# Attention score stabilisation and causal masking: shorter running-max range, and diagonal blocks zeroed after the exponential

A Trainium2 kernel in raw Bass, reviewed for correctness before it was run.

## The reference

~~~python
import numpy as np
import jax
import jax.numpy as jnp
def _softmax(x, axis=-1):
    return jax.nn.softmax(x, axis=axis)
def _gelu(x):
    return jax.nn.gelu(x, approximate=True)
def _silu(x):
    return jax.nn.silu(x)
def _sigmoid(x):
    return jax.nn.sigmoid(x)
def _layernorm(x, axis=-1, eps=1e-05):
    m = jnp.mean(x, axis=axis, keepdims=True)
    v = jnp.var(x, axis=axis, keepdims=True)
    return (x - m) / jnp.sqrt(v + eps)
def _scatter_add(tgt, idx, src, axis=0):
    return tgt.at[idx].add(src)
def _segment_sum(src, seg, n):
    return jax.ops.segment_sum(src, seg, n)
kernel_name = 'mk_adaln_d1_jaxref_r4_cea15e'
def setup_inputs(seed: int=0):
    np.random.seed(seed)
    _w = jnp.asarray
    def _L0_attn_setup():
        import math
        import jax, jax.numpy as jnp
        import numpy as np
        B, T, D_MODEL = (4, 256, 256)
        N_HEADS = 16
        HEAD_DIM = D_MODEL // N_HEADS
        TOP_K = 64
        def _scatter_last(base, idx, vals):
            d = base.shape[-1]
            k = idx.shape[-1]
            fb = base.reshape(-1, d)
            fi = idx.reshape(-1, k)
            fv = vals.reshape(-1, k)
            rows = jnp.arange(fb.shape[0])[:, None]
            return fb.at[rows, fi].set(fv).reshape(base.shape)
        def _sparsify_last_dim_topk(x, keep_k):
            if keep_k >= x.shape[-1]:
                return x
            _, idx = jax.lax.top_k(jnp.abs(x), keep_k)
            vals = jnp.take_along_axis(x, idx, axis=-1)
            return _scatter_last(jnp.zeros_like(x), idx, vals)
        def _forward(x, wq, wk, wv, wo):
            Bx, Tx, C = x.shape
            k_keep = min(TOP_K, Tx)
            feature_keep = min(HEAD_DIM, max(1, math.ceil(HEAD_DIM * (k_keep / Tx))))
            def proj(w):
                y = jnp.einsum('btc,dc->btd', x, w)
                return y.reshape(Bx, Tx, N_HEADS, HEAD_DIM).transpose(0, 2, 1, 3)
            q = _sparsify_last_dim_topk(proj(wq), feature_keep)
            k = _sparsify_last_dim_topk(proj(wk), feature_keep)
            v = _sparsify_last_dim_topk(proj(wv), feature_keep)
            scores = jnp.einsum('bhqd,bhkd->bhqk', q, k) / math.sqrt(HEAD_DIM)
            causal = jnp.triu(jnp.ones((Tx, Tx), dtype=bool), k=1)
            neg_inf = jnp.float32(-jnp.inf)
            scores = jnp.where(causal[None, None], neg_inf, scores)
            topk_vals, topk_idx = jax.lax.top_k(scores, k_keep)
            sparse_scores = _scatter_last(jnp.full_like(scores, neg_inf), topk_idx, topk_vals)
            attn = jax.nn.softmax(sparse_scores, axis=-1)
            out = jnp.einsum('bhqk,bhkd->bhqd', attn, v)
            out = out.transpose(0, 2, 1, 3).reshape(Bx, Tx, C)
            return jnp.einsum('btc,dc->btd', out, wo)
        key = jax.random.key(seed)
        kx, kq, kk, kv, ko = jax.random.split(key, 5)
        scale = 0.02
        x = jax.random.normal(kx, (B, T, D_MODEL), dtype=jnp.float32)
        wq = jax.random.normal(kq, (D_MODEL, D_MODEL), dtype=jnp.float32) * scale
        wk = jax.random.normal(kk, (D_MODEL, D_MODEL), dtype=jnp.float32) * scale
        wv = jax.random.normal(kv, (D_MODEL, D_MODEL), dtype=jnp.float32) * scale
        wo = jax.random.normal(ko, (D_MODEL, D_MODEL), dtype=jnp.float32) * scale
        return {'x': x, 'wq': wq, 'wk': wk, 'wv': wv, 'wo': wo}
    _L0_attn_in = _L0_attn_setup()
    def _L0_ffn_setup():
        import jax, jax.numpy as jnp
        import numpy as np
        B, S, HID, DFF, E, K = (4, 512, 256, 1024, 8, 512)
        key = jax.random.key(seed)
        ks = jax.random.split(key, 4)
        sc_h = 1.0 / np.sqrt(HID)
        sc_f = 1.0 / np.sqrt(DFF)
        return {'x': jax.random.normal(ks[0], (B, S, HID), jnp.float32), 'router_w': jax.random.normal(ks[1], (HID, E), jnp.float32) * sc_h, 'router_b': jnp.zeros((E,), jnp.float32), 'w1': jax.random.normal(ks[2], (E, HID, DFF), jnp.float32) * sc_h, 'b1': jnp.zeros((E, DFF), jnp.float32), 'w2': jax.random.normal(ks[3], (E, DFF, HID), jnp.float32) * sc_f, 'b2': jnp.zeros((E, HID), jnp.float32)}
    _L0_ffn_in = _L0_ffn_setup()
    _L0_c = _w((lambda *s: np.random.randn(*s).astype(np.float32) * 0.05)(4, 256))
    _L0_wmod = _w((lambda *s: np.random.randn(*s).astype(np.float32) * 0.05)(256, 6 * 256) * 256 ** (-0.5))
    _d = {'L0_attn_x': _L0_attn_in['x'], 'L0_attn_wq': _L0_attn_in['wq'], 'L0_attn_wk': _L0_attn_in['wk'], 'L0_attn_wv': _L0_attn_in['wv'], 'L0_attn_wo': _L0_attn_in['wo'], 'L0_ffn_router_w': _L0_ffn_in['router_w'], 'L0_ffn_router_b': _L0_ffn_in['router_b'], 'L0_ffn_w1': _L0_ffn_in['w1'], 'L0_ffn_b1': _L0_ffn_in['b1'], 'L0_ffn_w2': _L0_ffn_in['w2'], 'L0_ffn_b2': _L0_ffn_in['b2'], 'L0_c': _L0_c, 'L0_wmod': _L0_wmod}
    _x0 = _d['L0_attn_x']
    _d['L0_attn_x'] = jax.random.normal(jax.random.fold_in(jax.random.key(seed), 1), (4, 1024, 256), dtype=_x0.dtype)
    del _x0
    return _d
def reference(L0_attn_x, L0_attn_wq, L0_attn_wk, L0_attn_wv, L0_attn_wo, L0_ffn_router_w, L0_ffn_router_b, L0_ffn_w1, L0_ffn_b1, L0_ffn_w2, L0_ffn_b2, L0_c, L0_wmod):
    def _L0_attn_ref(x, wq, wk, wv, wo):
        import math
        import jax, jax.numpy as jnp
        import numpy as np
        B, T, D_MODEL = (4, 256, 256)
        N_HEADS = 16
        HEAD_DIM = D_MODEL // N_HEADS
        TOP_K = 64
        def _scatter_last(base, idx, vals):
            d = base.shape[-1]
            k = idx.shape[-1]
            fb = base.reshape(-1, d)
            fi = idx.reshape(-1, k)
            fv = vals.reshape(-1, k)
            rows = jnp.arange(fb.shape[0])[:, None]
            return fb.at[rows, fi].set(fv).reshape(base.shape)
        def _sparsify_last_dim_topk(x, keep_k):
            if keep_k >= x.shape[-1]:
                return x
            _, idx = jax.lax.top_k(jnp.abs(x), keep_k)
            vals = jnp.take_along_axis(x, idx, axis=-1)
            return _scatter_last(jnp.zeros_like(x), idx, vals)
        def _forward(x, wq, wk, wv, wo):
            Bx, Tx, C = x.shape
            k_keep = min(TOP_K, Tx)
            feature_keep = min(HEAD_DIM, max(1, math.ceil(HEAD_DIM * (k_keep / Tx))))
            def proj(w):
                y = jnp.einsum('btc,dc->btd', x, w)
                return y.reshape(Bx, Tx, N_HEADS, HEAD_DIM).transpose(0, 2, 1, 3)
            q = _sparsify_last_dim_topk(proj(wq), feature_keep)
            k = _sparsify_last_dim_topk(proj(wk), feature_keep)
            v = _sparsify_last_dim_topk(proj(wv), feature_keep)
            scores = jnp.einsum('bhqd,bhkd->bhqk', q, k) / math.sqrt(HEAD_DIM)
            causal = jnp.triu(jnp.ones((Tx, Tx), dtype=bool), k=1)
            neg_inf = jnp.float32(-jnp.inf)
            scores = jnp.where(causal[None, None], neg_inf, scores)
            topk_vals, topk_idx = jax.lax.top_k(scores, k_keep)
            sparse_scores = _scatter_last(jnp.full_like(scores, neg_inf), topk_idx, topk_vals)
            attn = jax.nn.softmax(sparse_scores, axis=-1)
            out = jnp.einsum('bhqk,bhkd->bhqd', attn, v)
            out = out.transpose(0, 2, 1, 3).reshape(Bx, Tx, C)
            return jnp.einsum('btc,dc->btd', out, wo)
        return _forward(x, wq, wk, wv, wo)
    def _L0_ffn_ref(x, router_w, router_b, w1, b1, w2, b2):
        import jax, jax.numpy as jnp
        import numpy as np
        B, S, HID, DFF, E, K = (4, 512, 256, 1024, 8, 512)
        b, s, h = x.shape
        xf = x.reshape(-1, h)
        logits = xf @ router_w + router_b
        scores = jax.nn.softmax(logits, axis=-1)
        G, idx = jax.lax.top_k(scores.T, K)
        toks = xf[idx]
        h1 = jax.nn.relu(jnp.einsum('ekh,ehf->ekf', toks, w1) + b1[:, None, :])
        eo = jnp.einsum('ekf,efh->ekh', h1, w2) + b2[:, None, :]
        contrib = (eo * G[..., None]).reshape(-1, h)
        y = jnp.zeros_like(xf).at[idx.reshape(-1)].add(contrib)
        return y.reshape(b, s, h)
    x = L0_attn_x
    mod = (_silu(L0_c) @ L0_wmod).reshape(L0_c.shape[0], 6, 1, -1)
    sa, ca, ga, sb, cb, gb = (mod[:, 0], mod[:, 1], mod[:, 2], mod[:, 3], mod[:, 4], mod[:, 5])
    ga = (2 * (ga >= 0) - 1) * jnp.maximum(jnp.abs(ga), 0.25)
    gb = (2 * (gb >= 0) - 1) * jnp.maximum(jnp.abs(gb), 0.25)
    h = _layernorm(x, axis=-1) * (1 + ca) + sa
    x = x + ga * _L0_attn_ref(h, L0_attn_wq, L0_attn_wk, L0_attn_wv, L0_attn_wo)
    h = _layernorm(x, axis=-1) * (1 + cb) + sb
    x = x + gb * _L0_ffn_ref(h, L0_ffn_router_w, L0_ffn_router_b, L0_ffn_w1, L0_ffn_b1, L0_ffn_w2, L0_ffn_b2)
    return x
_drawn_inputs = setup_inputs
def setup_inputs(seed=0):
    import zlib
    import numpy as np
    out = dict(_drawn_inputs(seed))
    spreads = {'L0_ffn_router_b': (0.0, 0.8), 'L0_ffn_b1': (0.0, 0.8), 'L0_ffn_b2': (0.0, 0.8)}
    factors = {'L0_attn_wq': 8.0, 'L0_attn_wk': 8.0, 'L0_attn_wv': 8.0, 'L0_attn_wo': 8.0}
    for name, (base, spread) in spreads.items():
        noise = np.random.default_rng([zlib.crc32(name.encode()), seed]).standard_normal(out[name].shape)
        drawn = base * np.exp(spread * noise) if base else spread * noise
        out[name] = jnp.asarray(drawn.astype(out[name].dtype))
    for name, factor in factors.items():
        out[name] = (out[name] * factor).astype(out[name].dtype)
    return out
~~~

## The kernel before

This version passed the check below.

Parts that the change does not touch are left out, as marked.

~~~python
from contextlib import ExitStack
import concourse.bass as bass
from concourse import mybir
ALU = mybir.AluOpType
ACT = mybir.ActivationFunctionType
AX = mybir.AxisListType
F32 = mybir.dt.float32
BF16 = mybir.dt.bfloat16
I32 = mybir.dt.int32
U32 = mybir.dt.uint32
P = 128
B, T, D = 4, 1024, 256
N = B * T
NT = T // P
NTALL = N // P
KD = D // P
NH, HD = 16, 16
HG = 4
NG = NH // HG
TOPK = 64
E, DFF, CAP = 8, 1024, 512
FO = DFF // P
CC = CAP // P
ROW = D + E
BIG = 1.0e30
TAKEN = -3.0e38
EPS = 1e-5
def build_kernel(nc, x, wq, wk, wv, wo, router_w, router_b, w1, b1, w2, b2, c, wmod, out):
    with ExitStack() as ctx:
        def sb(name, shape, dt=F32):
            return ctx.enter_context(nc.sbuf_tensor(name, shape, dt))
        def sem(name):
            return ctx.enter_context(nc.semaphore(name))
        out_rows = out.rearrange("b t d -> (b t) d")
        h_table = nc.dram_tensor("h_table", [N, ROW], F32, kind="Internal").ap()
        gb_table = nc.dram_tensor("gb_table", [B, D], F32, kind="Internal").ap()
        ps = ctx.enter_context(nc.psum_tensor("ps", [P, 8, 512], F32))
# ... lines 38 to 58 left out
        def sba(name, shape, dt=F32):
            return att.enter_context(nc.sbuf_tensor(name, shape, dt))
# ... lines 61 to 76 left out
        def sf(name, shape, dt=F32):
            return fst.enter_context(nc.sbuf_tensor(name, shape, dt))
        PB = 4
# ... lines 80 to 96 left out
        y_one2 = sf("y_one2", [P, 3 * NH, HD], BF16)
        x_in = sf("x_in", [P, 4, D])
        h_t = sf("h_t", [P, KD, 512])
        o_t = sf("o_t", [P, KD, T])
        qk = sf("qk", [P, NT, 2 * NH, HD])
        vv = sf("vv", [P, 2, NT, NH, HD + 1])
        k_st = sf("k_st", [P, 2, NT, HG, 2, HD])
        q_st = sf("q_st", [P, 2, NT, HG, 2, HD])
        o_tok = sf("o_tok", [P, NT, NH, HD])
        mx = sf("mx", [P, 512])
        qm = sf("qm", [P, 2, 512], BF16)
        k_far = sf("k_far", [P, T], BF16)
        k_max = sf("k_max", [P, 1])
        k_max1 = sf("k_max1", [P, 1])
        over = sf("over", [P, P], BF16)
        k_not = sf("k_not", [P, T], BF16)
        minus1 = sf("minus1", [P, 1], BF16)
        left = sf("left", [P, T], BF16)
        kd = sf("kd", [P, 2, T])
        ks = sf("ks", [P, 2, P])
# ... lines 117 to 141 left out
        c_sb, c_sig, g_row, g_row2 = (o_t[0:B, 0, i * D:(i + 1) * D] for i in range(4))
        wo_ga = sf("wo_ga", [P, KD, D])
        bc = sf("bc", [P, 2 * D])
        logit = sf("logit", [P, NT, E])
        l_max = sf("l_max", [P, NT])
        onesz = sf("onesz", [P, HG, P], BF16)
        sgn = sf("sgn", [P, 1])
        identb = sf("identb", [P, P], BF16)
        take = sf("take", [P, P], BF16)
        late = sf("late", [P, P], BF16)
        upto = sf("upto", [P, P], BF16)
        tie = sf("tie", [P, P])
        thr_w = sf("thr_w", [P, P])
        back = sf("back", [P, P], BF16)
        part_r = sf("part_r", [P, P])
        partner = sf("partner", [P, P], BF16)
        kinds = sf("kinds", [P, P], BF16)
        TINY = 1e-30
        FAR = 2.0 ** 60
# ... lines 161 to 174 left out
        f_x0 = [sem("f_x0_0"), sem("f_x0_1")]
        f_cexp, f_wt, f_n0 = sem("f_cexp"), sem("f_wt"), sem("f_n0")
        f_pr, f_out, f_var2, f_rstd2 = (sem(n) for n in ("f_pr", "f_out", "f_var2", "f_rstd2"))
        UNITS = (((1, 128, 384), (3, 384, 128)), ((0, 0, 512),), ((2, 256, 256), (6, 768, 256)), ((4, 512, 512),),
                 ((0, 512, 512),), ((1, 512, 512),), ((2, 512, 512),), ((3, 512, 512),), ((5, 640, 384), (7, 896, 128)))
        NU = len(UNITS)
        GA = B * NG
        FIRST = (1, 4)
        ring_at, m_at, pv_at = {}, {}, {}
        DIAG = (2, 3, 8)
        def tri_of(gi, u):
            return len(DIAG) * gi + DIAG.index(u) + 1
        def buf(u):
            q = ring_at[u] % 3
            return ps[:, 2 * q:2 * q + 2, :]
        def full_of(u):
            return f_full[ring_at[u] % 3], ring_at[u] // 3 + 1
        def free_of(u):
            return f_free[ring_at[u] % 3], ring_at[u] // 3 + 1
        def heads(g):
# ... lines 195 to 203 left out
        LAST = B - 1
# ... lines 205 to 217 left out
        with nc.Block() as blk:
            @blk.tensor
            def _(pe):
# ... lines 221 to 248 left out
                def other_mod():
                    u = ("MT",)
                    begin(u)
                    pe.wait_ge(s_mload2, 16)
                    mod_cols(buf(u)[:, 0, :], 2, 6).then_inc(full_of(u)[0], 1)
                def mod_as_rows():
                    u = ("MR",)
                    begin(u)
                    for bank, lo, n in ((0, 3 * D, 2 * D), (1, 5 * D, D)):
                        for k in range(KD):
                            m = pe.matmul(buf(u)[0:B, bank, 0:n], c_t[:, k, :], wmod_sb[:, k, lo:lo + n],
                                          start=k == 0, stop=k == KD - 1)
                    m.then_inc(full_of(u)[0], 1)
                def turn_w(i):
                    u = ("WT", i)
                    begin(u)
                    for w in ((0, 1), (2,))[i]:
                        pe.wait_ge(s_wload[w], 16)
                        for k in range(KD):
                            for h in range(KD):
                                m = pe.transpose(buf(u)[:, w % 2, k * D + h * P:k * D + (h + 1) * P],
                                                 w_nat[:, w, h, k * P:(k + 1) * P], ident[:, :])
                    m.then_inc(full_of(u)[0], 1)
                def turn_x(b, half):
                    u = ("T", b, half)
                    begin(u)
                    for t in range(4 * half, 4 * half + 4):
                        pe.wait_ge(f_xhat, NT * b + t + 1)
                        for k in range(KD):
                            m = pe.transpose(buf(u)[:, k, (t % 4) * P:(t % 4 + 1) * P], x_in[:, t % 4, k * P:(k + 1) * P], ident[:, :])
                    m.then_inc(full_of(u)[0], 1)
                def project(b, t):
                    u = ("Y", b, t)
# ... lines 282 to 284 left out
                    for bank, lo, n in ((0, 0, 2 * D), (1, 2 * D, D)):
                        if b == 0 and t == 0:
                            pe.wait_ge(f_wt, 2 + bank)
                        for k in range(KD):
                            m = pe.matmul(buf(u)[:, bank, 0:n], src[:, k, (t % 4) * P:(t % 4 + 1) * P], w_t[:, k, lo:lo + n],
                                          start=k == 0, stop=k == KD - 1)
                    m.then_inc(full_of(u)[0], 1)
                def rows(kind, n):
                    k = (kind, n)
# ... lines 294 to 301 left out
                def zero_rank(n):
# ... lines 303 to 306 left out
                    pe.matmul(o, kinds[:, :], k_not[:, 0:P], start=False, stop=False)
                    pe.matmul(o, identb[:, :], back[:, :], start=False, stop=True).then_inc(f_mfull, 1)
                def own_key(n):
                    m_begin(("D", n))
                    pe.wait_ge(f_kp, n + 1 if n == 0 else n + 2)
                    for h in range(HG):
                        m = pe.matmul(ps[:, 7, h * P:(h + 1) * P], k_one[:, h, :], kb[:, :], start=True, stop=True)
                    m.then_inc(f_mfull, 1)
                def lost(n):
                    m_begin(("W", n))
                    pe.wait_ge(f_uq, n + 1 if n == 0 else n + 2)
                    for h in range(HG):
                        o = ps[:, 7, h * P:(h + 1) * P]
# ... lines 320 to 322 left out
                def scores(gi, u):
                    par = gi % 2
                    if u == 0:
                        pe.wait_ge(f_kp, gi + 2)
                        pe.wait_ge(f_uq, gi + 2)
                    if gi == 0 and u == 2:
                        mod_as_rows()
                    for a in range(2):
                        begin(("S", gi, u, a))
                    lo = 0
                    for i, t0, w in UNITS[u]:
                        early = t0 < 512
                        diag = early and t0 == P * i
                        last = (i, t0, w) == UNITS[u][-1]
                        for h in range(HG):
                            r = slice(32 * h, 32 * h + 32)
                            o = buf(("S", gi, u, h // 2))[:, h % 2, lo:lo + w]
                            key = ks[r, par, :] if i == 0 else kd[r, par, P * i:P * i + P]
                            m = pe.matmul(o, key, qx[r, par, t0:t0 + w], start=True, stop=not early)
                            if h % 2 and last and not early:
                                m.then_inc(full_of(("S", gi, u, h // 2))[0], 1)
                        for h in range(HG * early):
                            r = slice(32 * h, 32 * h + 32)
                            o = buf(("S", gi, u, h // 2))[:, h % 2, lo:lo + w]
                            m = pe.matmul(o, over[r, :], qm[r, par, t0:t0 + w], start=False, stop=not diag)
                            if h % 2 and last and not diag:
                                m.then_inc(full_of(("S", gi, u, h // 2))[0], 1)
                        for h in range(HG * diag):
                            o = buf(("S", gi, u, h // 2))[:, h % 2, lo:lo + P]
                            m = pe.matmul(o, identb[:, :], late[:, :], start=False, stop=True)
                            if h % 2 and last:
                                m.then_inc(full_of(("S", gi, u, h // 2))[0], 1)
                        lo += w
                def chosen(gi, c, a):
                    u = ("Z", gi, c, a)
                    if a == 0 and c == 0:
                        pe.wait_ge(f_wk, gi + 1)
                        m_drained(("W", gi))
                    begin(u)
# ... lines 362 to 364 left out
                    if c == 0:
                        for h in (2 * a, 2 * a + 1):
                            m = pe.matmul(buf(u)[:, h % 2, 0:P], take[:, :], neg_in[:, h, :], start=False, stop=True)
                    m.then_inc(full_of(u)[0], 1)
                def values(gi, u, i, c, lo, t0, w, first=False):
                    o = t0 - 512 * c
                    for h in range(HG):
                        m = pe.matmul(ps[32 * h:32 * h + HD + 1, 6, o:o + w], vv[:, (gi // NG) % 2, i, HG * (gi % NG) + h, :],
                                      p_of(gi, u)[:, h, lo:lo + w], start=first, stop=False, skip_group_check=True)
                    return m
                def pv(gi, u):
                    c = 0 if u < 3 else 1
                    if u in (3, 8):
                        pe.wait_ge(f_tri, tri_of(gi, u))
                    for a in range(2):
                        if u in FIRST:
                            pe.wait_ge(*free_of(("Z", gi, c, a)))
                        elif u not in (3, 8):
                            pe.wait_ge(*free_of(("S", gi, u, a)))
                    if gi == 0 and u == 0:
                        pe.wait_ge(f_n0, 1)
                    if u in (0, 3) and 2 * gi + c:
                        pe.wait_ge(f_osb, 2 * gi + c)
                    if u == 0:
                        values(gi, 0, 1, 0, 0, 128, 384, first=True)
                        m = values(gi, 0, 3, 0, 384, 384, 128)
                    elif u == 1:
                        values(gi, 1, 0, 0, 0, 0, 128)
# ... lines 393 to 399 left out
                        m = values(gi, u, UNITS[u][0][0], 1, 0, 512, 512, first=u == 3)
                    if u == 2:
                        pe.drain().then_inc(f_O, 1)
                        return
                    m.then_inc(f_pv, 1)
                    pv_at[gi, u] = len(pv_at) + 1
                    if u == 8:
                        pe.drain().then_inc(f_O, 1)
                def pv_late(gi):
                    pe.wait_ge(f_tri, tri_of(gi, 2))
                    values(gi, 2, 6, 1, 256, 768, 256).then_inc(f_pv, 1)
                    pv_at[gi, 2] = len(pv_at) + 1
                def turn_back(gi, c):
                    m_begin(("O", gi, c))
                    pe.wait_ge(f_osb, 2 * gi + c + 1)
                    for q in range(4):
                        m = pe.transpose(ps[:, 7, q * P:(q + 1) * P], o_sb[:, q * P:(q + 1) * P], ident[:, :])
                    m.then_inc(f_mfull, 1)
                def weights_o(b):
# ... lines 419 to 424 left out
                def spread_mod(b):
                    m_begin(("BC", b))
                    pe.matmul(ps[:, 7, :], pick_b[:, :], mod_rows[:, 0:2 * D], start=True, stop=True).then_inc(f_mfull, 1)
                def turn_o(b, half):
                    u = ("OT", b, half)
                    begin(u)
                    pe.wait_ge(f_otok, 2 * b + half + 1)
                    for t in range(4 * half, 4 * half + 4):
                        for k in range(KD):
                            m = pe.transpose(buf(u)[:, k, (t % 4) * P:(t % 4 + 1) * P],
                                             o_tok[:, t].rearrange("p h d -> p (h d)")[:, k * P:(k + 1) * P], ident[:, :])
                    m.then_inc(full_of(u)[0], 1)
                def project_o(b, half):
                    u = ("P", b, half)
                    begin(u)
                    pe.wait_ge(*free_of(("OT", b, half)))
                    m_drained(("WO", b))
                    for t in range(4 * half, 4 * half + 4):
                        for k in range(KD):
                            m = pe.matmul(buf(u)[:, (t % 4) // 2, (t % 2) * D:(t % 2 + 1) * D], o_t[:, k, t * P:(t + 1) * P],
                                          wo_t[:, k, :], start=k == 0, stop=k == KD - 1)
                    m.then_inc(full_of(u)[0], 1)
                def turn_h(b, half):
                    u = ("HT", b, half)
                    begin(u)
                    for t in range(4 * half, 4 * half + 4):
                        pe.wait_ge(f_h2, NT * b + t + 1)
                        for k in range(KD):
                            m = pe.transpose(buf(u)[:, k, (t % 4) * P:(t % 4 + 1) * P], xr[:, t, k * P:(k + 1) * P], ident[:, :])
                    m.then_inc(full_of(u)[0], 1)
                def logits(b, hs):
                    m_begin(("L", b, hs))
                    for t in tiles_of(hs):
                        if t % 4 == 0:
                            pe.wait_ge(*free_of(("HT", b, t // 4)))
                        lo = ps[:, 7, t * E:(t + 1) * E]
                        for k in range(KD):
                            m = pe.matmul(lo, o_t[:, k, t * P:(t + 1) * P], rw_sb[:, k, :], start=k == 0, stop=k == KD - 1)
                    m.then_inc(f_mfull, 1)
                def flags():
                    m_begin(("F",))
                    pe.wait_ge(f_good, 1)
                    pe.matmul(ps[0:1, 7, 0:5], ones_f[:, 0:1], good[:, :], start=True, stop=True).then_inc(f_mfull, 1)
                turn_c()
                first_mod()
# ... lines 470 to 634 left out
            def _(pool):
# ... lines 636 to 648 left out
                        pool.wait_ge(f_mfull, m_at["Q1", n - 2] + 1)
                    else:
                        pool.wait_ge(f_stage, 4)
                    for dst, lo in ((k_st, NH), (q_st, 0)):
                        for s in range(2):
                            m = pool.tensor_copy(dst[:, n % 2, :, :, s, :], qk[:, :, lo + HG * g:lo + HG * g + HG, :])
                        m.then_inc(f_stage, 1)
                def tri(gi, u):
                    for a in range(2):
                        pool.wait_ge(*free_of(("S", gi, u, a)))
                    lo = 0
                    for i, t0, w in UNITS[u]:
                        if t0 == P * i and t0 >= 512:
                            p = p_of(gi, u)[:, :, lo:lo + P]
                            m = pool.affine_select(p, p, [[0, HG], [1, P]], ALU.is_ge, 0.0, base=0, channel_multiplier=-1)
                        lo += w
                    m.then_inc(f_tri, 1)
                def keep(b, t):
                    pool.wait_ge(f_one, NT * b + t + 1)
                    pool.wait_ge(*free_of(("Y", b, t)))
                    if b and t == 0:
                        pool.drain()
# ... lines 671 to 682 left out
                          allow_small_or_imprecise_dtypes=True)
                pool.iota(iota_lo[:, :], [[1, 32]], base=0, channel_multiplier=0,
                          allow_small_or_imprecise_dtypes=True)
                pool.iota(iota_hi[:, :], [[1, 16]], base=0, channel_multiplier=0,
                          allow_small_or_imprecise_dtypes=True)
                pool.iota(p_col[:, :], [[0, 1]], base=0, channel_multiplier=1,
                          allow_small_or_imprecise_dtypes=True)
                pool.iota(tile_no[:, :], [[P, NTALL]], base=0, channel_multiplier=0,
                          allow_small_or_imprecise_dtypes=True)
                pool.memset(late[:, :], 0.0)
                pool.memset(over[:, :], -(1.0 - 2.0 ** -7))
                pool.memset(upto[:, :], 1.0)
                pool.memset(tie[:, :], 0.0)
                pool.memset(part_r[:, :], 0.0)
                pool.memset(y_hi[:, :], 0.0)
                pool.memset(y_lo[:, :], 1.0)
                pool.memset(y_most[:, :], 0.0)
                pool.memset(n_lo[:, :], 1.0)
                pool.memset(z_lo[:, :, :], 1.0)
                pool.memset(vv[:, :, :, :, HD:HD + 1], 1.0)
                first_rstd(0, 0)
                pool.iota(thr_w[:, :], [[1, P]], base=1024 + 1 - TOPK, channel_multiplier=0,
                          allow_small_or_imprecise_dtypes=True)
                pool.iota(back[:, :], [[1, P]], base=-P, channel_multiplier=0,
                          allow_small_or_imprecise_dtypes=True)
                pool.tensor_copy(identb[:, :], ident[:, :])
                pool.drain()
                pool.affine_select(late[:, :], late[:, :], [[1, P]], ALU.is_ge, -BIG, base=0, channel_multiplier=-1)
                pool.affine_select(upto[:, :], upto[:, :], [[1, P]], ALU.is_ge, 0.0, base=0, channel_multiplier=-1)
                pool.affine_select(tie[:, :], tie[:, :], [[1, P]], ALU.is_ge, TINY, base=0, channel_multiplier=-1)
                for h in range(HG):
                    lo = 32 * h
                    pool.affine_select(part_r[:, lo + HD:lo + 32], part_r[:, lo + HD:lo + 32], [[-1, HD]],
                                       ALU.not_equal, 1.0, base=-lo, channel_multiplier=1)
                    pool.affine_select(part_r[:, lo:lo + HD], part_r[:, lo:lo + HD], [[-1, HD]],
                                       ALU.not_equal, 1.0, base=-lo - HD, channel_multiplier=1)
                pool.drain().then_inc(f_const, 1)
# ... lines 720 to 726 left out
                for gi in range(GA):
# ... lines 728 to 730 left out
                    t0 = 4 * (g - 1)
                    if gi == 0:
                        stage(1)
                    if g == 1 and post:
                        second_rstd(b - 1, (0, 1))
                    if g == 0 and pre:
                        first_rstd(b + 1, 0)
                    if tiles:
                        keep(b + 1, t0)
                    tri(gi, 2)
                    tri(gi, 3)
                    if g == 0 or g == 3 and pre:
                        stage(gi + 2)
                    if tiles:
                        keep(b + 1, t0 + 1)
                    if g == 1 and pre:
                        first_rstd(b + 1, 1)
                    if tiles:
                        keep(b + 1, t0 + 2)
# ... lines 750 to 761 left out
            def _(act):
                def take_w(i):
                    act.wait_ge(*full_of(("WT", i)))
                    for w in ((0, 1), (2,))[i]:
                        act.activation(w_t[:, :, w * D:(w + 1) * D],
                                       buf(("WT", i))[:, w % 2, :].rearrange("p (k d) -> p k d", k=KD), ACT.Copy).then_inc(f_wt, 1)
                    act.drain().then_inc(free_of(("WT", i))[0], 1)
                def take_mod_cols():
                    act.wait_ge(*full_of(("MT",)))
                    act.activation(mod_t[:, 2:6, :, :], buf(("MT",))[:, 0, 0:4 * KD * B].rearrange(
                        "p (j k b) -> p j k b", j=4, k=KD), ACT.Copy).then_inc(free_of(("MT",))[0], 1)
                def take_mod_rows():
                    act.wait_ge(*full_of(("MR",)))
                    act.activation(mod_rows[:, 0:2 * D], buf(("MR",))[0:B, 0, :], ACT.Copy)
                    act.activation(g_row, buf(("MR",))[0:B, 1, 0:D], ACT.Copy).then_inc(free_of(("MR",))[0], 1)
                    act.drain().then_inc(f_mraw, 1)
                def stage_half(half):
# ... lines 779 to 784 left out
                def evict_y(b, t):
                    u = ("Y", b, t)
                    i = NT * b + t
                    act.wait_ge(*full_of(u))
                    y = buf(u).rearrange("p a b -> p (a b)")[:, 0:3 * D]
                    y_abs, y_val, y_one = y_of(b, t)
# ... lines 791 to 793 left out
                    act.activation(y_abs.rearrange("p h d -> p (h d)"), y, ACT.Abs).then_inc(f_yev, 1)
                    act.activation(y_val.rearrange("p h d -> p (h d)"), y, ACT.Copy).then_inc(free_of(u)[0], 1)
                def count_kept(b, t):
                    i = NT * b + t
# ... lines 798 to 809 left out
                def exps(gi, u):
# ... lines 811 to 813 left out
                    for a in range(2):
                        w = ("S", gi, u, a)
                        act.wait_ge(*full_of(w))
                        act.activation(p_of(gi, u)[:, 2 * a:2 * a + 2, :], buf(w), ACT.Exp, scale=0.25).then_inc(free_of(w)[0], 1)
                def out_bank(gi, c):
                    i = 2 * gi + c
# ... lines 820 to 823 left out
                def evict_t(kind, b, half):
                    u = (kind, b, half)
                    act.wait_ge(*full_of(u))
                    act.activation(o_t[:, :, 512 * half:512 * half + 512], buf(u), ACT.Copy).then_inc(free_of(u)[0], 1)
                def router_exp(b, hs):
                    ts = slice(4 * hs[0], 4 * hs[-1] + 4)
# ... lines 830 to 911 left out
            def _(dve):
# ... lines 913 to 968 left out
                    dve.drain().then_inc(f_mod, 1)
                def first_half_keys():
                    dve.wait_ge(f_mfree, m_at["K0", 0] + 1)
                    h = slice(0, 512)
                    dve.tensor_scalar(k_not[:, h], kd[:, 0, h], 0.0, None, ALU.is_le)
                    dve.drain()
                    dve.tensor_tensor_scan(left[:, h], k_not[:, h], minus1[:, :].to_broadcast([P, 512]), TOPK + 0.5,
                                           ALU.add, ALU.add)
                    dve.drain().then_inc(f_cnr, 1)
                    dve.tensor_tensor_scan(mx[:, :], kd[:, 0, h], kd[:, 0, h], 0.0, ALU.max, ALU.max)
                    dve.tensor_scalar(k_far[:, h], k_not[:, h], -FAR, None, ALU.mult)
                    dve.scalar_tensor_tensor(kb[:, :], k_not[:, 0:P], FAR, kd[:, 0, 0:P], ALU.mult, ALU.add)
                    dve.scalar_tensor_tensor(k_one[:, :, :], kd[:, 0, 0:P].unsqueeze(1).to_broadcast([P, HG, P]), 0.0,
                                             onesz[:, :, :], ALU.is_gt, ALU.mult)
                    dve.scalar_tensor_tensor(k_opp[:, :, :], ks[:, 0, :].unsqueeze(1).to_broadcast([P, HG, P]), 0.0,
                                             onesz[:, :, :], ALU.is_lt, ALU.mult)
                    dve.drain().then_inc(f_kp, 1)
                def first_half_queries():
                    dve.wait_ge(f_mfree, m_at["Q0", 0] + 1)
# ... lines 988 to 991 left out
                def second_half_keys():
                    dve.wait_ge(f_mfree, m_at["K1", 0] + 1)
                    h = slice(512, T)
                    dve.tensor_scalar(k_not[:, h], kd[:, 0, h], 0.0, None, ALU.is_le)
                    dve.tensor_copy(carry[:, :], left[:, 511:512])
                    dve.drain()
                    dve.tensor_tensor_scan(left[:, h], k_not[:, h], minus1[:, :].to_broadcast([P, 512]), carry[:, :],
                                           ALU.add, ALU.add)
                    dve.drain()
                    dve.tensor_reduce(k_max1[:, :], kd[:, 0, h], AX.X, ALU.max)
                    dve.tensor_scalar(k_far[:, h], k_not[:, h], -FAR, None, ALU.mult)
                    dve.tensor_tensor(n_lo[:, :], n_lo[:, :], left[:, T - 1:T], ALU.min)
                    dve.drain()
                    dve.tensor_tensor(k_max[:, :], mx[:, 511:512], k_max1[:, :], ALU.max)
                    dve.drain()
                    dve.tensor_scalar(ks[:, 0, :], ks[:, 0, :], k_max[:, :], None, ALU.subtract)
                    dve.scalar_tensor_tensor(kd[:, 0, :], kd[:, 0, :], k_max[:, :], k_far[:, :], ALU.subtract, ALU.add).then_inc(f_kp, 1)
                    dve.scalar_tensor_tensor(qm[:, 0, :], mx[:, :], k_max[:, :], qx[:, 0, 0:512], ALU.subtract, ALU.mult)
                def second_half_queries():
                    dve.wait_ge(f_mfree, m_at["Q1", 0] + 1)
                    h = slice(512, T)
                    dve.scalar_tensor_tensor(uq[:, h], qx[:, 0, h], 0.0, left[:, h], ALU.is_gt, ALU.mult)
                    dve.drain().then_inc(f_uq, 1)
                def norm_stats(b, half):
                    if b:
                        dve.wait_ge(f_x, 16 * (2 * (b - 1) + half + 1))
                    else:
# ... lines 1019 to 1027 left out
                def normalize(b, half):
                    dve.wait_ge(f_rstd, 2 * b + half + 1)
                    for t in range(4 * half, 4 * half + 4):
                        dve.tensor_scalar(x_in[:, t % 4, :], x_in[:, t % 4, :] if b else xr[:, t, 0:D], mv[:, t, 0:1], rstd[:, t:t + 1],
                                          ALU.subtract, ALU.mult).then_inc(f_xhat, 1)
                def modulate(b, half):
                    u = ("T", b, half)
                    dve.wait_ge(*full_of(u))
                    v = ("Y", b - 1, NT - 1 if b > 1 else 3) if half == 0 else ("Y", b, 3)
                    if b:
                        dve.wait_ge(*full_of(v))
                    for k in range(KD):
                        m = dve.tensor_scalar(h_of(b, half)[:, k, :], buf(u)[:, k, :], mod_t[:, 1, k, b:b + 1], mod_t[:, 0, k, b:b + 1],
                                              ALU.mult, ALU.add)
                    dve.drain().then_inc(free_of(u)[0], 1)
                    dve.nop().then_inc(f_hT, 1)
                    dve.nop().then_inc(f_xfree, 1)
# ... lines 1045 to 1068 left out
                    dve.wait_ge(f_mfree, m_at["K1", n] + 1)
                    dve.tensor_scalar(k_not[:, :], kx, 0.0, None, ALU.is_le)
                    dve.drain()
                    dve.tensor_tensor_scan(left[:, :], k_not[:, :], minus1[:, :].to_broadcast([P, T]), TOPK + 0.5,
                                           ALU.add, ALU.add)
                    dve.drain().then_inc(f_cnr, 1)
                def keys(n):
                    par = n % 2
                    kx = kd[:, par, :]
                    dve.tensor_tensor_scan(mx[:, :], kx[:, 0:512], kx[:, 0:512], 0.0, ALU.max, ALU.max)
                    dve.tensor_reduce(k_max1[:, :], kx[:, 512:T], AX.X, ALU.max)
                    dve.tensor_scalar(k_far[:, :], k_not[:, :], -FAR, None, ALU.mult)
                    dve.tensor_tensor(n_lo[:, :], n_lo[:, :], left[:, T - 1:T], ALU.min)
                    dve.scalar_tensor_tensor(kb[:, :], k_not[:, 0:P], FAR, kx[:, 0:P], ALU.mult, ALU.add)
                    dve.scalar_tensor_tensor(k_one[:, :, :], kx[:, 0:P].unsqueeze(1).to_broadcast([P, HG, P]), 0.0,
                                             onesz[:, :, :], ALU.is_gt, ALU.mult)
                    dve.scalar_tensor_tensor(k_opp[:, :, :], ks[:, par, :].unsqueeze(1).to_broadcast([P, HG, P]), 0.0,
                                             onesz[:, :, :], ALU.is_lt, ALU.mult)
                    dve.drain()
                    dve.tensor_tensor(k_max[:, :], mx[:, 511:512], k_max1[:, :], ALU.max)
                    dve.drain()
                    dve.tensor_scalar(ks[:, par, :], ks[:, par, :], k_max[:, :], None, ALU.subtract)
                    dve.scalar_tensor_tensor(kx, kx, k_max[:, :], k_far[:, :], ALU.subtract, ALU.add).then_inc(f_kp, 1)
                def queries(n):
                    par = n % 2
                    dve.wait_ge(f_mfree, m_at["Q1", n] + 1)
                    dve.scalar_tensor_tensor(qm[:, par, :], mx[:, :], k_max[:, :], qx[:, par, 0:512], ALU.subtract, ALU.mult)
                    dve.scalar_tensor_tensor(uq[:, :], qx[:, par, :], 0.0, left[:, :], ALU.is_gt, ALU.mult)
                    dve.tensor_scalar(q_has[:, :], qx[:, par, 0:P], 0.0, 1024.0, ALU.is_gt, ALU.mult)
                    dve.drain().then_inc(f_uq, 1)
                def zero_rank(n):
                    m_full(("G", n))
                    dve.tensor_scalar(z_rank[:, :], ps[:, 7, 0:P], 15872.0, 2.0 ** -6, ALU.add, ALU.max).then_inc(f_mfree, 1)
                    dve.drain()
                    with nc.allow_low_precision("compared with half-integers of seven bits"):
                        dve.reciprocal(wk_r[:, :], z_rank[:, :]).then_inc(f_wk, 1)
# ... lines 1105 to 1112 left out
                def negatives(n):
                    m_full(("W", n))
                    dve.tensor_tensor(neg_in[:, :, :], ps[:, 7, :].rearrange("p (h t) -> p h t", h=HG),
                                      thr_w[:, :].unsqueeze(1).to_broadcast([P, HG, P]), ALU.is_ge).then_inc(f_mfree, 1)
                def mask(gi, c, a):
                    u = ("Z", gi, c, a)
                    dve.wait_ge(*free_of(("S", gi, FIRST[c], a)))
                    dve.wait_ge(*full_of(u))
                    pb = p_of(gi, FIRST[c])[:, 2 * a:2 * a + 2, :]
                    dve.scalar_tensor_tensor(pb, buf(u), 1.0, pb, ALU.is_gt, ALU.mult).then_inc(free_of(u)[0], 1)
                def out_rows_of(gi, c):
                    m_full(("O", gi, c))
# ... lines 1125 to 1145 left out
                def residual(b, half):
                    u = ("P", b, half)
                    if half == 0 and b:
                        dve.wait_ge(f_xr, 16 * b)
                    dve.wait_ge(*full_of(u))
                    x4 = xr[:, 4 * half:4 * half + 4, 0:D]
                    dve.tensor_tensor(x4, buf(u).rearrange("p a (t d) -> p (a t) d", d=D), x4, ALU.add).then_inc(free_of(u)[0], 1)
                    dve.drain()
                    if half or b == LAST:
# ... lines 1155 to 1222 left out
                def flag():
                    m_full(("F",))
                    dve.tensor_reduce(good[0:1, 0:1], ps[0:1, 7, 0:5], AX.X, ALU.add).then_inc(f_mfree, 1)
                    dve.drain()
                    dve.tensor_scalar(bad_f[:, :], good[0:1, 0:1], 5.0 * P, None, ALU.is_lt)
# ... lines 1228 to 1336 left out
        def sg(name, shape, dt=F32):
            return gen.enter_context(nc.sbuf_tensor("gen_" + name, shape, dt))
# ... lines 1339 to 1389 left out
        with nc.Block() as blk:
# ... lines 1391 to 1472 left out
            def _(pe):
                general = pe.value_load(bad_f[0:1, 0:1])
                with pe.If(general == 1):
                    with pe.Fori(0, B) as b:
# ... lines 1477 to 1481 left out
                        m.then_inc(s_woT, 1)
                        pe.matmul(ps[:, 7, :], pick_b[:, :], mod_rows[:, 0:2 * D], start=True, stop=True).then_inc(s_bc, 1)
                        def turn(t):
                            pe.wait_ge(s_xhat, NT * b + t + 1)
# ... lines 1486 to 1705 left out
        WB = 4
# ... lines 1707 to 2033 left out
_INS = ["L0_attn_x", "L0_attn_wq", "L0_attn_wk", "L0_attn_wv", "L0_attn_wo", "L0_ffn_router_w", "L0_ffn_router_b",
        "L0_ffn_w1", "L0_ffn_b1", "L0_ffn_w2", "L0_ffn_b2", "L0_c", "L0_wmod"]
_OUTS = [((B, T, D), "float32")]
def kernel(**inputs):
# ... lines 2038 to 2043 left out
    for name in _INS:
        a = _np.ascontiguousarray(inputs[name])
        arrays[f"in_{name}_dram"] = a
        args.append(nc.dram_tensor(f"in_{name}_dram", a.shape, _mybir.dt.from_np(a.dtype), kind="ExternalInput").ap())
    for i, (shape, dtype) in enumerate(_OUTS):
        dt = _mybir.dt.from_np(_np.dtype(dtype))
        args.append(nc.dram_tensor(f"out_{i}_dram", shape, dt, kind="ExternalOutput").ap())
# ... lines 2051 to 2054 left out
~~~

## The change

The running-maximum correction of the scores is kept only for the first 256 queries (`RUN`) instead of 512. This shortens the DVE scan and the `over` matmuls. The causal mask of the early diagonal blocks moves from a `late` matmul before the exponential to a Pool `affine_select` after it, as the later blocks already do. `DIAG`, `tri` and `pv` are extended so that units 0 and 1 also go through Pool, and `late` disappears.

~~~diff
--- before.py
+++ after.py
@@ -102,10 +102,11 @@
         vv = sf("vv", [P, 2, NT, NH, HD + 1])
         k_st = sf("k_st", [P, 2, NT, HG, 2, HD])
         q_st = sf("q_st", [P, 2, NT, HG, 2, HD])
         o_tok = sf("o_tok", [P, NT, NH, HD])
-        mx = sf("mx", [P, 512])
-        qm = sf("qm", [P, 2, 512], BF16)
+        RUN = 256
+        mx = sf("mx", [P, RUN])
+        qm = sf("qm", [P, 2, RUN], BF16)
         k_far = sf("k_far", [P, T], BF16)
         k_max = sf("k_max", [P, 1])
         k_max1 = sf("k_max1", [P, 1])
         over = sf("over", [P, P], BF16)
@@ -147,9 +148,8 @@
         onesz = sf("onesz", [P, HG, P], BF16)
         sgn = sf("sgn", [P, 1])
         identb = sf("identb", [P, P], BF16)
         take = sf("take", [P, P], BF16)
-        late = sf("late", [P, P], BF16)
         upto = sf("upto", [P, P], BF16)
         tie = sf("tie", [P, P])
         thr_w = sf("thr_w", [P, P])
         back = sf("back", [P, P], BF16)
@@ -180,9 +180,9 @@
         NU = len(UNITS)
         GA = B * NG
         FIRST = (1, 4)
         ring_at, m_at, pv_at = {}, {}, {}
-        DIAG = (2, 3, 8)
+        DIAG = (0, 1, 2, 3, 8)
         def tri_of(gi, u):
             return len(DIAG) * gi + DIAG.index(u) + 1
         def buf(u):
             q = ring_at[u] % 3
@@ -330,27 +330,21 @@
                     for a in range(2):
                         begin(("S", gi, u, a))
                     lo = 0
                     for i, t0, w in UNITS[u]:
-                        early = t0 < 512
-                        diag = early and t0 == P * i
+                        run = max(min(RUN - t0, w), 0)
                         last = (i, t0, w) == UNITS[u][-1]
                         for h in range(HG):
                             r = slice(32 * h, 32 * h + 32)
                             o = buf(("S", gi, u, h // 2))[:, h % 2, lo:lo + w]
                             key = ks[r, par, :] if i == 0 else kd[r, par, P * i:P * i + P]
-                            m = pe.matmul(o, key, qx[r, par, t0:t0 + w], start=True, stop=not early)
-                            if h % 2 and last and not early:
+                            m = pe.matmul(o, key, qx[r, par, t0:t0 + w], start=True, stop=not run)
+                            if h % 2 and last and not run:
                                 m.then_inc(full_of(("S", gi, u, h // 2))[0], 1)
-                        for h in range(HG * early):
+                        for h in range(HG * (run > 0)):
                             r = slice(32 * h, 32 * h + 32)
-                            o = buf(("S", gi, u, h // 2))[:, h % 2, lo:lo + w]
-                            m = pe.matmul(o, over[r, :], qm[r, par, t0:t0 + w], start=False, stop=not diag)
-                            if h % 2 and last and not diag:
-                                m.then_inc(full_of(("S", gi, u, h // 2))[0], 1)
-                        for h in range(HG * diag):
-                            o = buf(("S", gi, u, h // 2))[:, h % 2, lo:lo + P]
-                            m = pe.matmul(o, identb[:, :], late[:, :], start=False, stop=True)
+                            o = buf(("S", gi, u, h // 2))[:, h % 2, lo:lo + run]
+                            m = pe.matmul(o, over[r, :], qm[r, par, t0:t0 + run], start=False, stop=True)
                             if h % 2 and last:
                                 m.then_inc(full_of(("S", gi, u, h // 2))[0], 1)
                         lo += w
                 def chosen(gi, c, a):
@@ -373,15 +367,13 @@
                                       p_of(gi, u)[:, h, lo:lo + w], start=first, stop=False, skip_group_check=True)
                     return m
                 def pv(gi, u):
                     c = 0 if u < 3 else 1
-                    if u in (3, 8):
+                    if u in DIAG:
                         pe.wait_ge(f_tri, tri_of(gi, u))
-                    for a in range(2):
-                        if u in FIRST:
-                            pe.wait_ge(*free_of(("Z", gi, c, a)))
-                        elif u not in (3, 8):
-                            pe.wait_ge(*free_of(("S", gi, u, a)))
+                    else:
+                        for a in range(2):
+                            pe.wait_ge(*free_of(("Z", gi, c, a) if u in FIRST else ("S", gi, u, a)))
                     if gi == 0 and u == 0:
                         pe.wait_ge(f_n0, 1)
                     if u in (0, 3) and 2 * gi + c:
                         pe.wait_ge(f_osb, 2 * gi + c)
@@ -405,9 +397,8 @@
                     pv_at[gi, u] = len(pv_at) + 1
                     if u == 8:
                         pe.drain().then_inc(f_O, 1)
                 def pv_late(gi):
-                    pe.wait_ge(f_tri, tri_of(gi, 2))
                     values(gi, 2, 6, 1, 256, 768, 256).then_inc(f_pv, 1)
                     pv_at[gi, 2] = len(pv_at) + 1
                 def turn_back(gi, c):
                     m_begin(("O", gi, c))
@@ -654,12 +645,12 @@
                             m = pool.tensor_copy(dst[:, n % 2, :, :, s, :], qk[:, :, lo + HG * g:lo + HG * g + HG, :])
                         m.then_inc(f_stage, 1)
                 def tri(gi, u):
                     for a in range(2):
-                        pool.wait_ge(*free_of(("S", gi, u, a)))
+                        pool.wait_ge(*free_of(("Z", gi, 0, a) if u == 1 else ("S", gi, u, a)))
                     lo = 0
                     for i, t0, w in UNITS[u]:
-                        if t0 == P * i and t0 >= 512:
+                        if t0 == P * i:
                             p = p_of(gi, u)[:, :, lo:lo + P]
                             m = pool.affine_select(p, p, [[0, HG], [1, P]], ALU.is_ge, 0.0, base=0, channel_multiplier=-1)
                         lo += w
                     m.then_inc(f_tri, 1)
@@ -688,9 +679,8 @@
                 pool.iota(p_col[:, :], [[0, 1]], base=0, channel_multiplier=1,
                           allow_small_or_imprecise_dtypes=True)
                 pool.iota(tile_no[:, :], [[P, NTALL]], base=0, channel_multiplier=0,
                           allow_small_or_imprecise_dtypes=True)
-                pool.memset(late[:, :], 0.0)
                 pool.memset(over[:, :], -(1.0 - 2.0 ** -7))
                 pool.memset(upto[:, :], 1.0)
                 pool.memset(tie[:, :], 0.0)
                 pool.memset(part_r[:, :], 0.0)
@@ -706,9 +696,8 @@
                 pool.iota(back[:, :], [[1, P]], base=-P, channel_multiplier=0,
                           allow_small_or_imprecise_dtypes=True)
                 pool.tensor_copy(identb[:, :], ident[:, :])
                 pool.drain()
-                pool.affine_select(late[:, :], late[:, :], [[1, P]], ALU.is_ge, -BIG, base=0, channel_multiplier=-1)
                 pool.affine_select(upto[:, :], upto[:, :], [[1, P]], ALU.is_ge, 0.0, base=0, channel_multiplier=-1)
                 pool.affine_select(tie[:, :], tie[:, :], [[1, P]], ALU.is_ge, TINY, base=0, channel_multiplier=-1)
                 for h in range(HG):
                     lo = 32 * h
@@ -736,8 +725,10 @@
                     if g == 0 and pre:
                         first_rstd(b + 1, 0)
                     if tiles:
                         keep(b + 1, t0)
+                    tri(gi, 0)
+                    tri(gi, 1)
                     tri(gi, 2)
                     tri(gi, 3)
                     if g == 0 or g == 3 and pre:
                         stage(gi + 2)
@@ -974,9 +965,9 @@
                     dve.drain()
                     dve.tensor_tensor_scan(left[:, h], k_not[:, h], minus1[:, :].to_broadcast([P, 512]), TOPK + 0.5,
                                            ALU.add, ALU.add)
                     dve.drain().then_inc(f_cnr, 1)
-                    dve.tensor_tensor_scan(mx[:, :], kd[:, 0, h], kd[:, 0, h], 0.0, ALU.max, ALU.max)
+                    dve.tensor_tensor_scan(mx[:, :], kd[:, 0, 0:RUN], kd[:, 0, 0:RUN], 0.0, ALU.max, ALU.max)
                     dve.tensor_scalar(k_far[:, h], k_not[:, h], -FAR, None, ALU.mult)
                     dve.scalar_tensor_tensor(kb[:, :], k_not[:, 0:P], FAR, kd[:, 0, 0:P], ALU.mult, ALU.add)
                     dve.scalar_tensor_tensor(k_one[:, :, :], kd[:, 0, 0:P].unsqueeze(1).to_broadcast([P, HG, P]), 0.0,
                                              onesz[:, :, :], ALU.is_gt, ALU.mult)
@@ -997,17 +988,17 @@
                     dve.drain()
                     dve.tensor_tensor_scan(left[:, h], k_not[:, h], minus1[:, :].to_broadcast([P, 512]), carry[:, :],
                                            ALU.add, ALU.add)
                     dve.drain()
-                    dve.tensor_reduce(k_max1[:, :], kd[:, 0, h], AX.X, ALU.max)
+                    dve.tensor_reduce(k_max1[:, :], kd[:, 0, RUN:T], AX.X, ALU.max)
                     dve.tensor_scalar(k_far[:, h], k_not[:, h], -FAR, None, ALU.mult)
                     dve.tensor_tensor(n_lo[:, :], n_lo[:, :], left[:, T - 1:T], ALU.min)
                     dve.drain()
-                    dve.tensor_tensor(k_max[:, :], mx[:, 511:512], k_max1[:, :], ALU.max)
+                    dve.tensor_tensor(k_max[:, :], mx[:, RUN - 1:RUN], k_max1[:, :], ALU.max)
                     dve.drain()
                     dve.tensor_scalar(ks[:, 0, :], ks[:, 0, :], k_max[:, :], None, ALU.subtract)
                     dve.scalar_tensor_tensor(kd[:, 0, :], kd[:, 0, :], k_max[:, :], k_far[:, :], ALU.subtract, ALU.add).then_inc(f_kp, 1)
-                    dve.scalar_tensor_tensor(qm[:, 0, :], mx[:, :], k_max[:, :], qx[:, 0, 0:512], ALU.subtract, ALU.mult)
+                    dve.scalar_tensor_tensor(qm[:, 0, :], mx[:, :], k_max[:, :], qx[:, 0, 0:RUN], ALU.subtract, ALU.mult)
                 def second_half_queries():
                     dve.wait_ge(f_mfree, m_at["Q1", 0] + 1)
                     h = slice(512, T)
                     dve.scalar_tensor_tensor(uq[:, h], qx[:, 0, h], 0.0, left[:, h], ALU.is_gt, ALU.mult)
@@ -1074,26 +1065,26 @@
                     dve.drain().then_inc(f_cnr, 1)
                 def keys(n):
                     par = n % 2
                     kx = kd[:, par, :]
-                    dve.tensor_tensor_scan(mx[:, :], kx[:, 0:512], kx[:, 0:512], 0.0, ALU.max, ALU.max)
-                    dve.tensor_reduce(k_max1[:, :], kx[:, 512:T], AX.X, ALU.max)
+                    dve.tensor_tensor_scan(mx[:, :], kx[:, 0:RUN], kx[:, 0:RUN], 0.0, ALU.max, ALU.max)
+                    dve.tensor_reduce(k_max1[:, :], kx[:, RUN:T], AX.X, ALU.max)
                     dve.tensor_scalar(k_far[:, :], k_not[:, :], -FAR, None, ALU.mult)
                     dve.tensor_tensor(n_lo[:, :], n_lo[:, :], left[:, T - 1:T], ALU.min)
                     dve.scalar_tensor_tensor(kb[:, :], k_not[:, 0:P], FAR, kx[:, 0:P], ALU.mult, ALU.add)
                     dve.scalar_tensor_tensor(k_one[:, :, :], kx[:, 0:P].unsqueeze(1).to_broadcast([P, HG, P]), 0.0,
                                              onesz[:, :, :], ALU.is_gt, ALU.mult)
                     dve.scalar_tensor_tensor(k_opp[:, :, :], ks[:, par, :].unsqueeze(1).to_broadcast([P, HG, P]), 0.0,
                                              onesz[:, :, :], ALU.is_lt, ALU.mult)
                     dve.drain()
-                    dve.tensor_tensor(k_max[:, :], mx[:, 511:512], k_max1[:, :], ALU.max)
+                    dve.tensor_tensor(k_max[:, :], mx[:, RUN - 1:RUN], k_max1[:, :], ALU.max)
                     dve.drain()
                     dve.tensor_scalar(ks[:, par, :], ks[:, par, :], k_max[:, :], None, ALU.subtract)
                     dve.scalar_tensor_tensor(kx, kx, k_max[:, :], k_far[:, :], ALU.subtract, ALU.add).then_inc(f_kp, 1)
                 def queries(n):
                     par = n % 2
                     dve.wait_ge(f_mfree, m_at["Q1", n] + 1)
-                    dve.scalar_tensor_tensor(qm[:, par, :], mx[:, :], k_max[:, :], qx[:, par, 0:512], ALU.subtract, ALU.mult)
+                    dve.scalar_tensor_tensor(qm[:, par, :], mx[:, :], k_max[:, :], qx[:, par, 0:RUN], ALU.subtract, ALU.mult)
                     dve.scalar_tensor_tensor(uq[:, :], qx[:, par, :], 0.0, left[:, :], ALU.is_gt, ALU.mult)
                     dve.tensor_scalar(q_has[:, :], qx[:, par, 0:P], 0.0, 1024.0, ALU.is_gt, ALU.mult)
                     dve.drain().then_inc(f_uq, 1)
                 def zero_rank(n):
~~~

## The check

The check is the build for the chip, then a run in the instruction-level simulator with its race detector on. The run must end, and the outputs must be finite and agree with the reference within bounds. The ways it can end:

A. it passes
B. a data race: two accesses to the same memory (SBUF, PSUM or DRAM) that nothing orders, a PSUM bank conflict among them
C. a semaphore race: a wait that different increments can meet, or an increment or clear that is not ordered with a wait and can change what the wait sees
D. deadlock or hang: instructions wait on each other for ever, whether the build finds the cycle, the simulator stops, or the run times out
E. NaN or inf turns up in an output or on the way
F. wrong values: finite, but they differ from the reference by more than the check allows
G. a read of memory that was never written or still holds another tile's data, or an access out of bounds
H. the build refuses the kernel: no space, an operand or instruction that the hardware rules do not allow, or a check of the builder such as low-precision accumulation
I. the chip stops the program with an error

## The review, before the run

**Score groups and `full` counts.**
- `run = max(min(RUN - t0, w), 0)` gives 128 for (1,128,384), 256 for (0,0,512), and 0 for (3,384), (2,256) and every entry from 512 on.
- In unit 0 the last entry has run 0, so the key matmuls of h=1 and h=3 increment. In unit 1 the `over` matmuls increment. Each `full` therefore gets exactly one increment per `a`.
- Unit 2 already put the increment on a late entry's key matmul after an earlier entry's accumulation, and PE finishes in order.
- A closing matmul over only part of the opened columns also has a precedent, since `late` covered 128 of 384 or 512.
- The next `start=True` in that bank clears only written-bits (the Trainium skill, PSUM page), and the earlier entry is complete by then. Safe.

**Consistency of the correction.** Queries below 256 meet only key tiles 0 and 1, and both apply `qm` over exactly those columns. Queries from 256 to 511 get no correction from any tile, so each softmax row has one common offset.

**Maxima.** `k_max` combines `mx[:, RUN - 1:RUN]` with a reduction over `RUN:T`, so all 1024 keys are covered. A drain stands between producers and consumer. The shapes of `mx`, `qm` and `qx[:, par, 0:RUN]` agree.

**Numerics.**
- Projections have a standard deviation near 0.16·16 = 2.56, with extremes near 13.
- A not-yet-masked late key in a corrected row has an exponent of at most about 13·13/4 ≈ 42, which is finite in bf16 and fp32. `affine_select` then replaces it with 0.
- For queries from 256 on, top-64 still includes zero scores. The denominator is at worst around exp(-42), far above underflow.

**Tile `p`.**
- ACT writes it, DVE `mask` rewrites unit 1, Pool selects, and PE reads.
- `tri` waits on S free for ACT. For unit 1 it waits on `("Z", gi, 0, a)` for both `a`, which `mask` increments, so Pool follows DVE.
- `pv` waits on `tri_of`. Reuse by a later `exps` is gated by `f_pv`, which follows PE's read.
- Units 0 and 2 now issue two selects with one increment on the second. Unit 8 already did this.
- `pv_late` drops its wait, but `pv(gi, 2)` now waits on the same count earlier in PE order.

**`f_tri` counts.** There are five per group, in the order 0, 1, 2, 3, 8, and the wait is 5·gi + index + 1. Pool issues 0, 1, 2, 3 in that order. The call for unit 8 lies in the omitted tail, as before.

**Removed tensor.** Every visible use of `late` is gone. `identb` is still used by `zero_rank`.

**Least trusted place: Pool's program order.**
- `tri(gi, 0)` stands behind `second_rstd(b - 1, (0, 1))`, `first_rstd(b + 1, 0)` and `keep(b + 1, t0)`.
- Formerly PE first waited on this group's `f_tri` at `pv(gi, 3)`. Now it needs Pool at `pv(gi, 0)`.
- If PE issues `project(b + 1, t0)`, or a transpose that DVE needs before `f_one` or the variance, between those two calls, PE and Pool wait on each other for ever. The PE schedule is not shown.
- The keep of `t0` sits ahead of units 2 and 3, and the next keeps follow `tri(gi, 3)`. That spacing suggests the projection is issued around unit 0 or 1, before the delayed `pv(gi, 0)`.
- The wait on Z itself looks harmless. `mask` needs S, Z and the ranks, none of which visibly needs this group's `pv`, and Pool was about to wait for unit 3 anyway.

The cycle cannot be excluded from the visible lines, but the visible spacing points to a schedule that runs. Everything else closes.

Chances: A 0.56, B 0.08, C 0.02, D 0.21, E 0.02, F 0.06, G 0.01, H 0.03, I 0.01.

Forecast: A

## The result

The version produced NaN or inf.

~~~text
NonfiniteError: dt.float32@ps_set+1024:[[4096, 128], [1, 1024]]_acted has 1 nonfinite elements, 0.000762939453125%
~~~

## The repair

A later version passed the same check. Against the failing version:

~~~diff
--- before.py
+++ after.py
@@ -674,19 +674,19 @@
                           allow_small_or_imprecise_dtypes=True)
                 pool.iota(iota_lo[:, :], [[1, 32]], base=0, channel_multiplier=0,
                           allow_small_or_imprecise_dtypes=True)
                 pool.iota(iota_hi[:, :], [[1, 16]], base=0, channel_multiplier=0,
                           allow_small_or_imprecise_dtypes=True)
                 pool.iota(p_col[:, :], [[0, 1]], base=0, channel_multiplier=1,
                           allow_small_or_imprecise_dtypes=True)
                 pool.iota(tile_no[:, :], [[P, NTALL]], base=0, channel_multiplier=0,
                           allow_small_or_imprecise_dtypes=True)
-                pool.memset(over[:, :], -(1.0 - 2.0 ** -7))
+                pool.memset(over[:, :], -0.625)
                 pool.memset(upto[:, :], 1.0)
                 pool.memset(tie[:, :], 0.0)
                 pool.memset(part_r[:, :], 0.0)
                 pool.memset(y_hi[:, :], 0.0)
                 pool.memset(y_lo[:, :], 1.0)
                 pool.memset(y_most[:, :], 0.0)
                 pool.memset(n_lo[:, :], 1.0)
                 pool.memset(z_lo[:, :, :], 1.0)
                 pool.memset(vv[:, :, :, :, HD:HD + 1], 1.0)
~~~

## Why

**What the message says.** `ps_set+1024` with 1024 contiguous elements per partition is the middle third of the PSUM ring, `ps[:, 2:4, :]`. 128 × 1024 = 131072, and 0.000762939453125% of that is exactly one element. `_acted` points to a ScalarE result over a whole `buf(w)`, which fits the `ACT.Exp, scale=0.25` in `exps`. One exponential left the finite range. fp32 ends near exp(88.7), so the raw score there was above about 355.

**Which scores can be positive.** Write q for the query's entry, k_j for the key, and mx_t for the running maximum up to query t. `keys` subtracts `k_max`, and the `over` matmul adds back (1 − 2^-7)·q·(k_max − mx_t) for queries 0 to 255. The score becomes q·(k_j − mx_t) − q·(k_max − mx_t)/128.

- A causal key has k_j ≤ mx_t, so its score is not positive, and the 1/128 exceeds bf16 rounding of `qm`.
- Queries from 256 on get no correction, and q·(k_j − k_max) is not positive.
- A late key in a diagonal block of the first 256 queries can have k_j far above mx_t. Its score can approach q·k_max.

Formerly `pe.matmul(o, identb[:, :], late[:, :], start=False, stop=True)` added −1e30 there before the exponential. The change removed it and left masking to `affine_select` after the exponential. That order was already in use where `t0 >= 512`, but those blocks never receive the `over` correction.

**Why 355 is reached.** Independent draws would not reach it: about 13 · 13 = 169. However, `x` is drawn from `fold_in(jax.random.key(seed), 1)` and `wq` from the second key of `split(key, 5)`. Under JAX's partitionable threefry these are the same key. The first 256 token rows of batch 0 then equal the 256 rows of `wq` before scaling. Token t's entry for feature t is about 0.02 · 8 · 256 ≈ 41. With T = 1024 only one feature per head is kept, and that entry would win. A late key only about 8.7 to 9 above mx_t then gives a score above 355, and 8.7 is about 3.4 standard deviations of 2.56. `RUN = 256` fits this reading. No run shown confirms the key coincidence.

**The repair.** Its one changed line, `pool.memset(over[:, :], -0.625)`, is the whole cure. The late score becomes q·(k_j − mx_t) − 0.375·q·(k_max − mx_t), at most 0.625·q·(k_max − mx_t). Overflow now needs q·(k_max − mx_t) above about 568, or a gap near 13.8 for q = 41. The row's own best key sinks to at worst −0.375·q·(k_max − mx_t)/4, still far from underflow at these sizes. All columns of a row share the same shift, so the softmax is unchanged.

This removes the overflow itself and does not merely quiet the checker, but only for data of this size. It is a balance between overflow and underflow, not a bound. Masking before the exponential again, as the earlier version did, would keep the late scores from overflowing whatever the data (not run on this version). The narrowed `RUN`, the new `f_tri` counts and the added `tri` calls stay as they were in the version that passed.

**Not settled.** The log does not say which group, unit or query held the element.

## On a chip

Possibly only the checker objects: in the code the late position is later overwritten by `affine_select` with fill 0.0, so an infinity there should not reach the `values` matmuls if the select truly replaces. What the chip's `Exp` writes for a finite input this large, and whether the select replaces rather than multiplies, is not shown, so harm on a chip is neither shown nor excluded.

## The review in hindsight

The step that went wrong: "A not-yet-masked late key in a corrected row has an exponent of at most about 13·13/4 ≈ 42". The review found the exact place, late keys in corrected rows now exponentiated before masking. It closed it with a bound that assumes `h` and `wq` are independent, so that both factors stay near five standard deviations.

The printed reference gave reason to check. `L0_attn_x` is redrawn from `jax.random.fold_in(jax.random.key(seed), 1)`, while `wq` comes from a split of the same `key(seed)`. If the two keys coincide, the first 256 tokens of batch 0 are the rows of `wq`, and the entry is 0.16 · 256 ≈ 41 rather than 13. Then 41 · 9 / 4 ≈ 92 exceeds 88.7.

The kernel gave a second hint. If no exponent could pass 42 in size, no running-maximum correction would be needed at all, and the new limit of exactly 256 equals the number of `wq` rows.

For queries from 256 on the same section rightly judged only underflow, since no score there can be positive. The overflow bound for the corrected rows deserved actual data. E received 0.02, and the largest doubt, 0.21 for D, went to Pool's order. The deadlock feared there did not show up before this stop, and the repair leaves that order untouched.

## What to carry to other kernels

When a mask moves from before an exponential to after it, the masked positions are exponentiated too, so bound them separately. A running maximum over causal keys bounds only those keys and says nothing about the late ones. Before relying on a precedent elsewhere in the kernel, check whether those blocks get the same shift. Take magnitudes from how the inputs are really drawn, including random keys shared between activations and weights, and ask what size of score the existing stabiliser was built for.
